# Graph message passing with sorted edges, node update and residual layer normalisation

A Trainium2 kernel in Tile, and a series of changes to it. Each change is traced through the code, then its result is given.

The kernel sorts edges by block of 128 destination nodes: masks and scans on VectorE and two matmuls give each edge a slot, and GpSimd scatters its record to `records` in DRAM. The node stage writes `table1`, the records come back into `slots` after all scatters, and a radial basis is computed in slices of `basis`. `edge_sums` gathers table rows per tile of 128 edges, multiplies them by a one-hot matrix on TensorE into PSUM, carries running sums between groups, and gathers each block's last sum. Between two such passes an update stage fills `table2`, and the end normalises each row into `out`. Tile orders the accesses to tiles, and `add_manual_dep` ties the reload of `slots` to the scatters.

## The inputs

The reference program's inputs, by name, type and shape:

~~~text
x: float32 [1250, 512]
src: int32 [40000]
dst: int32 [40000]
edge_attr_3: float32 [40000, 3]
edge_weight: float32 [40000]
L0_gnn_W1: float32 [128, 128]
L0_gnn_b1: float32 [128]
L0_gnn_W2: float32 [20, 384]
L0_gnn_b2: float32 [384]
L0_gnn_W3: float32 [128, 384]
L0_gnn_b3: float32 [384]
L0_gnn_U: float32 [128, 128]
L0_gnn_V: float32 [128, 128]
L0_gnn_Wu1: float32 [256, 128]
L0_gnn_bu1: float32 [128]
L0_gnn_Wu2: float32 [128, 384]
L0_gnn_bu2: float32 [384]
~~~

## The kernel

This version passes the check below.

~~~python
import math
from contextlib import ExitStack
import numpy as np
import concourse.bass as bass
import concourse.tile as tile
from concourse import mybir
from concourse._compat import with_exitstack
F32 = mybir.dt.float32
I32 = mybir.dt.int32
AF = mybir.ActivationFunctionType
ALU = mybir.AluOpType
AX = mybir.AxisListType
PSUM = bass.MemoryType.PSUM
P = 128
R_CUT = 1.4415
N_RBF = 20
EPS = 1e-05
REC = 8
FEAT = 32
GROUP = 4
MAGIC = 12582912.0
TWO_PI = float(np.nextafter(np.float32(2.0 * math.pi), np.float32(0.0)))
@with_exitstack
def gnn_resnorm(
    ctx: ExitStack,
    tc: tile.TileContext,
    x: bass.AP,
    src: bass.AP,
    dst: bass.AP,
    edge_attr: bass.AP,
    edge_weight: bass.AP,
    w1: bass.AP,
    b1: bass.AP,
    w2: bass.AP,
    b2: bass.AP,
    w3: bass.AP,
    b3: bass.AP,
    u: bass.AP,
    v: bass.AP,
    wu1: bass.AP,
    bu1: bass.AP,
    wu2: bass.AP,
    bu2: bass.AP,
    out: bass.AP,
):
    nc = tc.nc
    n_nodes, width = x.shape
    n_edges = src.shape[0]
    C = 128
    V = 3 * C
    NB = -(-n_nodes // P)
    tail = n_nodes - (NB - 1) * P
    EP = max(p for p in range(1, P + 1) if n_edges % p == 0)
    EJ = n_edges // EP
    NG = n_edges // (GROUP * P) + NB
    NT = NG * GROUP
    const = ctx.enter_context(tc.tile_pool(name="const", bufs=1))
    nodes = ctx.enter_context(tc.tile_pool(name="nodes", bufs=1))
    edges = ctx.enter_context(tc.tile_pool(name="edges", bufs=1))
    sort_scope = ctx.enter_context(ExitStack())
    sort_pool = sort_scope.enter_context(tc.tile_pool(name="sort", bufs=1))
    dst_i = sort_pool.tile([EP, EJ], I32)
    nc.sync.dma_start(dst_i, dst.rearrange("(p j) -> p j", p=EP))
    src_e = sort_pool.tile([EP, EJ], I32)
    nc.sync.dma_start(src_e, src.rearrange("(p j) -> p j", p=EP))
    attr_e = sort_pool.tile([EP, EJ, 3], F32)
    nc.sync.dma_start(attr_e, edge_attr.rearrange("(p j) k -> p j k", p=EP))
    weight_e = sort_pool.tile([EP, EJ], F32)
    nc.sync.dma_start(weight_e, edge_weight.rearrange("(p j) -> p j", p=EP))
    xt = nodes.tile([P, NB, width], F32)
    nc.vector.memset(xt[:, NB - 1, :], 0.0)
    nc.scalar.dma_start(
        xt[:, : NB - 1, :], x[: (NB - 1) * P, :].rearrange("(b p) f -> p b f", p=P)
    )
    nc.scalar.dma_start(xt[:tail, NB - 1, :], x[(NB - 1) * P :, :])
    def load(ap, shape, name):
        t = const.tile(shape, F32, name=name)
        nc.scalar.dma_start(t, ap)
        return t
    def rows(ap, first, count):
        return bass.AP(tensor=ap.tensor, offset=ap.offset + first, ap=[[0, P], [1, count]])
    w1_sb = load(w1, [C, C], "w1_sb")
    w3_sb = load(w3, [C, V], "w3_sb")
    b1_sb = load(b1.rearrange("(p o) -> p o", o=1), [C, 1], "b1_sb")
    b3_sb = load(rows(b3, 0, V), [P, V], "b3_sb")
    w2_sb = const.tile([P, V], F32)
    for i in range(GROUP):
        nc.scalar.dma_start(w2_sb[i * FEAT : i * FEAT + N_RBF, :], w2)
        nc.scalar.dma_start(
            w2_sb[i * FEAT + N_RBF : i * FEAT + N_RBF + 1, :], b2.rearrange("(o f) -> o f", o=1)
        )
    u_sb = load(u, [C, C], "u_sb")
    v_sb = load(v, [C, C], "v_sb")
    wu1_sb = load(wu1.rearrange("(h p) f -> p h f", p=C), [C, 2, C], "wu1_sb")
    bu1_sb = load(bu1.rearrange("(p o) -> p o", o=1), [C, 1], "bu1_sb")
    wu2_sb = const.tile([C, 2, C], F32)
    bu2_sb = const.tile([P, 2, C], F32)
    for h, first in ((0, 0), (1, 2 * C)):
        nc.scalar.dma_start(wu2_sb[:, h, :], wu2[:, first : first + C])
        nc.scalar.dma_start(bu2_sb[:, h, :], rows(bu2, first, C))
    diff = const.tile([P, P], I32)
    nc.gpsimd.iota(diff, pattern=[[1, P]], base=0, channel_multiplier=-1)
    ident = const.tile([P, P], F32)
    nc.vector.tensor_scalar(ident, diff, 0.0, None, op0=ALU.is_equal)
    before = const.tile([P, P], F32)
    nc.vector.tensor_scalar(before, diff, 0.0, None, op0=ALU.is_gt)
    ones = const.tile([P, EJ], F32)
    nc.vector.memset(ones, 1.0)
    lane = const.tile([P, P], F32)
    nc.gpsimd.iota(
        lane, pattern=[[1, P]], base=0, channel_multiplier=0, allow_small_or_imprecise_dtypes=True
    )
    group_no = const.tile([P, NG], F32)
    nc.gpsimd.iota(
        group_no, pattern=[[1, NG]], base=0, channel_multiplier=0,
        allow_small_or_imprecise_dtypes=True,
    )
    part = const.tile([P, 1], F32)
    nc.gpsimd.iota(
        part, pattern=[[0, 1]], base=0, channel_multiplier=1, allow_small_or_imprecise_dtypes=True
    )
    half_n = const.tile([P, N_RBF], F32)
    nc.gpsimd.iota(
        half_n, pattern=[[1, N_RBF]], base=1, channel_multiplier=0,
        allow_small_or_imprecise_dtypes=True,
    )
    nc.vector.tensor_scalar(half_n, half_n, 0.5, None, op0=ALU.mult)
    zeros = const.tile([P, width], F32)
    nc.vector.memset(zeros, 0.0)
    records = tc.dram_tile([P * NT, REC], F32, name="records")
    table1 = tc.dram_tile([NB * P, V + 2 * C], F32, name="table1")
    table2 = tc.dram_tile([NB * P, width], F32, name="table2")
    sums1 = tc.dram_tile([NG * P, width], F32, name="sums1")
    sums2 = tc.dram_tile([NG * P, width], F32, name="sums2")
    slots = edges.tile([P, NT, REC], F32)
    nc.gpsimd.memset(slots, 0.0)
    nc.gpsimd.memset(slots[:, :, 3], 1.0)
    nc.gpsimd.memset(slots[:, :, 4], -1.0)
    nc.sync.dma_start(records.rearrange("(p t) f -> p t f", t=NT), slots)
    blk_i = sort_pool.tile([EP, EJ], I32)
    nc.vector.tensor_scalar(blk_i, dst_i, 7, None, op0=ALU.logical_shift_right)
    low_i = sort_pool.tile([EP, EJ], I32)
    nc.vector.tensor_scalar(low_i, dst_i, P - 1, None, op0=ALU.bitwise_and)
    rec_e = sort_pool.tile([EP, EJ, REC], F32)
    nc.gpsimd.memset(rec_e[:, :, 6:8], 0.0)
    nc.gpsimd.tensor_copy(rec_e[:, :, 0:3], attr_e)
    nc.gpsimd.tensor_copy(rec_e[:, :, 3], weight_e)
    nc.gpsimd.tensor_copy(rec_e[:, :, 4], low_i)
    nc.gpsimd.tensor_copy(rec_e[:, :, 5], src_e)
    mine = sort_pool.tile([EP, NB, EJ], F32)
    upto = sort_pool.tile([EP, NB, EJ], F32)
    for b in range(NB):
        nc.vector.tensor_scalar(mine[:, b, :], blk_i, float(b), None, op0=ALU.is_equal)
        nc.vector.tensor_tensor_scan(
            upto[:, b, :], ones[:EP, :EJ], mine[:, b, :], 0.0, op0=ALU.mult, op1=ALU.add
        )
    total = sort_pool.tile([EP, NB], F32)
    nc.vector.tensor_copy(total, upto[:, :, EJ - 1])
    start = edges.tile([P, NB], F32)
    end = edges.tile([P, NB], F32)
    first = sort_pool.tile([EP, NB], F32)
    with tc.tile_pool(name="ps_sort", bufs=1, space=PSUM) as ps_sort:
        rows_before = ps_sort.tile([EP, NB], F32)
        nc.tensor.matmul(rows_before, before[:EP, :EP], total, start=True, stop=True)
        count = ps_sort.tile([P, NB], F32)
        nc.tensor.matmul(count, ones[:EP, :P], total, start=True, stop=True)
        groups_i = edges.tile([P, NB], I32)
        nc.vector.tensor_scalar(groups_i, count, float(GROUP * P - 1), None, op0=ALU.add)
        nc.vector.tensor_scalar(
            groups_i, groups_i, (GROUP * P).bit_length() - 1, None, op0=ALU.logical_shift_right
        )
        groups = edges.tile([P, NB], F32)
        nc.vector.tensor_scalar(groups, groups_i, 1.0, None, op0=ALU.max)
        nc.vector.tensor_tensor_scan(end, ones[:, :NB], groups, 0.0, op0=ALU.mult, op1=ALU.add)
        nc.vector.tensor_sub(start, end, groups)
        nc.vector.tensor_scalar(
            first, start[:EP, :], float(GROUP * P), -1.0, op0=ALU.mult, op1=ALU.add
        )
        nc.vector.tensor_add(first, first, rows_before)
    for b in range(NB):
        nc.vector.scalar_tensor_tensor(
            upto[:, b, :], upto[:, b, :], first[:, b : b + 1], mine[:, b, :],
            op0=ALU.add, op1=ALU.mult,
        )
    slot = sort_pool.tile([EP, EJ], F32)
    nc.vector.tensor_reduce(slot, upto.rearrange("p b j -> p j b"), AX.X, ALU.add)
    slot_i = sort_pool.tile([EP, EJ], I32)
    nc.vector.tensor_copy(slot_i, slot)
    tile_i = sort_pool.tile([EP, EJ], I32)
    nc.vector.tensor_scalar(tile_i, slot_i, 7, None, op0=ALU.logical_shift_right)
    lane_i = sort_pool.tile([EP, EJ], I32)
    nc.vector.tensor_scalar(lane_i, slot_i, P - 1, None, op0=ALU.bitwise_and)
    row_i = sort_pool.tile([EP, EJ], I32)
    nc.vector.scalar_tensor_tensor(row_i, lane_i, float(NT), tile_i, op0=ALU.mult, op1=ALU.add)
    scatters = []
    for j in range(EJ):
        st = nc.gpsimd.indirect_dma_start(
            out=records,
            out_offset=bass.IndirectOffsetOnAxis(ap=row_i[:, j : j + 1], axis=0),
            in_=rec_e[:, j, :],
            in_offset=None,
        )
        tc.declare_no_dep(st.ins, group="scatters", reason="each edge has a slot of its own")
        tc.add_to_no_dep_group("scatters", st.ins)
        scatters.append(st)
    keep = edges.tile([P, NG], F32)
    nc.vector.tensor_scalar(keep, group_no, start[:, 0:1], None, op0=ALU.not_equal)
    for b in range(1, NB):
        nc.vector.scalar_tensor_tensor(
            keep, group_no, start[:, b : b + 1], keep, op0=ALU.not_equal, op1=ALU.mult
        )
    last_f = edges.tile([P, NB], F32)
    nc.vector.tensor_scalar(last_f, end, -1.0, float(P), op0=ALU.add, op1=ALU.mult)
    last_i = edges.tile([P, NB], I32)
    nc.vector.tensor_scalar(last_i, last_f, part, None, op0=ALU.add)
    with tc.tile_pool(name="node1", bufs=1) as one, tc.tile_pool(
        name="node2", bufs=2
    ) as two, tc.tile_pool(name="ps_node", bufs=2, space=PSUM) as ps_node:
        s_t = one.tile([C, NB * P], F32)
        h_t = one.tile([C, NB * P], F32)
        for b0 in range(0, NB, 4):
            n = min(4, NB - b0)
            cols = slice(b0 * P, (b0 + n) * P)
            tp = ps_node.tile([P, 4 * P], F32)
            for b in range(n):
                nc.tensor.transpose(tp[:, b * P : (b + 1) * P], xt[:, b0 + b, V:], ident)
            nc.vector.tensor_copy(s_t[:, cols], tp[:, : n * P])
            hp = ps_node.tile([C, 4 * P], F32)
            nc.tensor.matmul(hp[:, : n * P], w1_sb, s_t[:, cols], start=True, stop=True)
            nc.scalar.activation(h_t[:, cols], hp[:, : n * P], AF.Silu, bias=b1_sb)
        for b in range(NB):
            pp = ps_node.tile([P, V], F32)
            nc.tensor.matmul(pp, h_t[:, b * P : (b + 1) * P], w3_sb, start=True, stop=True)
            s1 = two.tile([P, C], F32)
            nc.vector.tensor_add(s1, pp[:, :C], b3_sb[:, :C])
            row = two.tile([P, V + 2 * C], F32)
            nc.vector.tensor_mul(
                row[:, :V].rearrange("p (c k) -> p c k", k=3),
                xt[:, b, :V].rearrange("p (c k) -> p c k", k=3),
                s1[:, :, None].to_broadcast([P, C, 3]),
            )
            nc.vector.tensor_add(row[:, V:], pp[:, C:], b3_sb[:, C:])
            nc.sync.dma_start(table1[b * P : (b + 1) * P, :], row)
    sort_scope.close()
    got = nc.sync.dma_start(slots, records.rearrange("(p t) f -> p t f", t=NT))
    sync = mybir.DependencyInfo(mybir.DependencyClass.Sync, mybir.DependencyReason.DATA)
    for st in scatters:
        tc.add_manual_dep(got.ins, st.ins.name, sync, reason="it reads all edges' records")
    src_i = edges.tile([P, NT], I32)
    nc.vector.tensor_copy(src_i, slots[:, :, 5])
    basis = edges.tile([P, NT, FEAT], F32)
    nc.gpsimd.memset(basis[:, :, N_RBF:], 0.0)
    nc.gpsimd.memset(basis[:, :, N_RBF], 1.0)
    NQ = 8
    TQ = NT // NQ
    norm = 0.5 * math.sqrt(2.0 / R_CUT)
    with tc.tile_pool(name="rbf", bufs=2) as rbf:
        for q in range(NQ):
            ts = slice(q * TQ, (q + 1) * TQ)
            r = slots[:, ts, 3]
            ratio = rbf.tile([P, TQ], F32)
            nc.vector.tensor_scalar(ratio, r, 1.0 / R_CUT, 1.0, op0=ALU.mult, op1=ALU.min)
            turn = rbf.tile([P, TQ, N_RBF + 1], F32)
            nc.vector.tensor_mul(
                turn[:, :, :N_RBF],
                ratio[:, :, None].to_broadcast([P, TQ, N_RBF]),
                half_n[:, None, :].to_broadcast([P, TQ, N_RBF]),
            )
            nc.vector.tensor_scalar(
                turn[:, :, N_RBF], ratio, 0.5, 0.25, op0=ALU.mult, op1=ALU.add
            )
            whole = rbf.tile([P, TQ, N_RBF + 1], F32)
            nc.vector.tensor_scalar(whole, turn, MAGIC, MAGIC, op0=ALU.add, op1=ALU.subtract)
            nc.vector.tensor_sub(turn, turn, whole)
            wave = rbf.tile([P, TQ, N_RBF + 1], F32)
            nc.scalar.activation(wave, turn, AF.Sin, scale=TWO_PI)
            inv = rbf.tile([P, TQ], F32)
            nc.vector.reciprocal(inv, r)
            nc.vector.scalar_tensor_tensor(inv, r, R_CUT, inv, op0=ALU.is_lt, op1=ALU.mult)
            cut = rbf.tile([P, TQ], F32)
            nc.vector.tensor_scalar(
                cut, wave[:, :, N_RBF], norm, norm, op0=ALU.mult, op1=ALU.add
            )
            nc.vector.tensor_mul(cut, cut, inv)
            nc.vector.tensor_mul(
                basis[:, ts, :N_RBF],
                wave[:, :, :N_RBF],
                cut[:, :, None].to_broadcast([P, TQ, N_RBF]),
            )
    def edge_sums(table, sums, message, old, new, pool, ps_agg):
        wide = table.shape[1]
        running = zeros
        for g in range(NG):
            agg = ps_agg.tile([P, width], F32, name="agg")
            for i in range(GROUP):
                t = g * GROUP + i
                rows_t = pool.tile([P, wide], F32, name="rows_t", bufs=6)
                nc.gpsimd.indirect_dma_start(
                    out=rows_t,
                    out_offset=None,
                    in_=table,
                    in_offset=bass.IndirectOffsetOnAxis(ap=src_i[:, t : t + 1], axis=0),
                )
                hot = pool.tile([P, P], F32, name="hot", bufs=4)
                nc.vector.tensor_scalar(hot, lane, slots[:, t, 4:5], None, op0=ALU.is_equal)
                nc.tensor.matmul(
                    agg, hot, message(t, rows_t), start=(i == 0), stop=(i == GROUP - 1)
                )
            total_g = pool.tile([P, width], F32, name="total_g", bufs=4)
            nc.vector.scalar_tensor_tensor(
                total_g, running, keep[:, g : g + 1], agg, op0=ALU.mult, op1=ALU.add
            )
            nc.sync.dma_start(sums[g * P : (g + 1) * P, :], total_g)
            running = total_g
        for b in range(NB):
            block = pool.tile([P, width], F32, name="block", bufs=4)
            nc.gpsimd.indirect_dma_start(
                out=block,
                out_offset=None,
                in_=sums,
                in_offset=bass.IndirectOffsetOnAxis(ap=last_i[:, b : b + 1], axis=0),
            )
            nc.vector.tensor_add(new[:, b, :], old[:, b, :], block)
    x1 = nodes.tile([P, NB, width], F32)
    with tc.tile_pool(name="msg", bufs=3) as pool, tc.tile_pool(
        name="ps_agg", bufs=2, space=PSUM
    ) as ps_agg, tc.tile_pool(name="ps_eb", bufs=4, space=PSUM) as ps_eb, tc.tile_pool(
        name="ps_bt", bufs=2, space=PSUM
    ) as ps_bt:
        basis_t = {}
        def message1(t, rows_t):
            g, i = divmod(t, GROUP)
            if i == 0:
                tp = ps_bt.tile([P, P], F32, name="tp")
                nc.tensor.transpose(
                    tp, basis[:, t : t + GROUP, :].rearrange("p t f -> p (t f)"), ident
                )
                basis_t[g] = pool.tile([P, P], F32, name="basis_t")
                nc.scalar.copy(basis_t[g], tp)
            ks = slice(i * FEAT, i * FEAT + N_RBF + 1)
            eb = ps_eb.tile([P, V], F32, name="eb")
            nc.tensor.matmul(eb, basis_t[g][ks, :], w2_sb[ks, :], start=True, stop=True)
            msg = pool.tile([P, V + 2 * C], F32, name="msg")
            mv = msg[:, :V].rearrange("p (c k) -> p c k", k=3)
            nc.vector.tensor_mul(
                mv,
                rows_t[:, :V].rearrange("p (c k) -> p c k", k=3),
                eb[:, :C, None].to_broadcast([P, C, 3]),
            )
            nc.vector.tensor_mul(msg[:, V:], rows_t[:, V:], eb[:, C:])
            for k in range(3):
                nc.vector.scalar_tensor_tensor(
                    mv[:, :, k], msg[:, V + C :], slots[:, t, k : k + 1], mv[:, :, k],
                    op0=ALU.mult, op1=ALU.add,
                )
            return msg[:, : V + C]
        edge_sums(table1, sums1, message1, xt, x1, pool, ps_agg)
    with tc.tile_pool(name="upd1", bufs=1) as one, tc.tile_pool(
        name="upd2", bufs=2
    ) as two, tc.tile_pool(name="ps_upd", bufs=1, space=PSUM) as ps_upd:
        vu = one.tile([P, NB, V], F32)
        vv = one.tile([P, NB, V], F32)
        s_t = one.tile([C, NB, P], F32)
        length = one.tile([P, NB, C], F32)
        for b in range(NB):
            tp = ps_upd.tile([P, 4, P], F32, name="tp", bufs=2)
            for i in range(4):
                nc.tensor.transpose(tp[:, i, :], x1[:, b, i * C : (i + 1) * C], ident)
            x_t = two.tile([P, 3, P], F32)
            nc.vector.tensor_copy(x_t, tp[:, :3, :])
            nc.scalar.copy(s_t[:, b, :], tp[:, 3, :])
            vu_p = ps_upd.tile([P, 3, C], F32)
            vut_p = ps_upd.tile([C, 3, P], F32)
            for i in range(3):
                nc.tensor.matmul(vu_p[:, i, :], x_t[:, i, :], u_sb, start=True, stop=True)
            nc.tensor.matmul(
                vut_p.rearrange("p i n -> p (i n)"),
                u_sb, x_t.rearrange("p i n -> p (i n)"), start=True, stop=True,
            )
            nc.scalar.copy(vu[:, b, :], vu_p.rearrange("p i c -> p (i c)"))
            vu_t = two.tile([C, 3, P], F32)
            nc.vector.tensor_copy(vu_t, vut_p)
            vv_p = ps_upd.tile([P, 3, C], F32)
            for i in range(3):
                nc.tensor.matmul(vv_p[:, i, :], vu_t[:, i, :], v_sb, start=True, stop=True)
            vv_flat = vv_p.rearrange("p i c -> p (i c)")
            nc.scalar.copy(vv[:, b, :], vv_flat)
            square = two.tile([P, V], F32)
            nc.scalar.activation(square, vv_flat, AF.Square)
            nc.vector.tensor_reduce(
                length[:, b, :], square.rearrange("p (c k) -> p c k", k=3), AX.X, ALU.add
            )
        nc.scalar.activation(length, length, AF.Sqrt)
        for b in range(NB):
            np_ = ps_upd.tile([P, P], F32, name="tp", bufs=2)
            nc.tensor.transpose(np_, length[:, b, :], ident)
            n_t = two.tile([C, P], F32)
            nc.vector.tensor_copy(n_t, np_)
            hp = ps_upd.tile([C, P], F32)
            nc.tensor.matmul(hp, wu1_sb[:, 0, :], n_t, start=True, stop=False)
            nc.tensor.matmul(hp, wu1_sb[:, 1, :], s_t[:, b, :], start=False, stop=True)
            h_t = two.tile([C, P], F32)
            nc.scalar.activation(h_t, hp, AF.Silu, bias=bu1_sb)
            sp = ps_upd.tile([P, 2, C], F32)
            nc.tensor.matmul(
                sp.rearrange("p h c -> p (h c)"),
                h_t, wu2_sb.rearrange("p h c -> p (h c)"), start=True, stop=True,
            )
            s13 = two.tile([P, 2, C], F32)
            nc.vector.tensor_add(s13, sp, bu2_sb)
            row = two.tile([P, width], F32)
            nc.vector.tensor_mul(
                row[:, :V].rearrange("p (c k) -> p c k", k=3),
                vu[:, b, :].rearrange("p (c k) -> p c k", k=3),
                s13[:, 0, :, None].to_broadcast([P, C, 3]),
            )
            prod = two.tile([P, V], F32)
            nc.vector.tensor_mul(prod, row[:, :V], vv[:, b, :])
            dot = two.tile([P, C], F32)
            nc.vector.tensor_reduce(
                dot, prod.rearrange("p (c k) -> p c k", k=3), AX.X, ALU.add
            )
            nc.vector.tensor_add(row[:, V:], dot, s13[:, 1, :])
            nc.sync.dma_start(table2[b * P : (b + 1) * P, :], row)
    with tc.tile_pool(name="fin", bufs=3) as pool, tc.tile_pool(
        name="ps_fin", bufs=2, space=PSUM
    ) as ps_agg:
        nc.vector.tensor_add(xt, xt, x1)
        edge_sums(table2, sums2, lambda t, rows_t: rows_t, xt, x1, pool, ps_agg)
        stats = pool.tile([P, NB, 6], F32, bufs=1)
        moments = pool.tile([P, NB, 2], F32, bufs=1)
        for b in range(NB):
            nc.vector.bn_stats(stats[:, b, :], x1[:, b, :])
            nc.vector.bn_aggr(moments[:, b, :], stats[:, b, :])
        scale = pool.tile([P, NB], F32, bufs=1)
        nc.vector.tensor_scalar(scale, moments[:, :, 1], EPS, None, op0=ALU.add)
        nc.scalar.activation(scale, scale, AF.Sqrt)
        nc.vector.reciprocal(scale, scale)
        for b in range(NB):
            y = pool.tile([P, width], F32)
            nc.vector.tensor_scalar(
                y, x1[:, b, :], moments[:, b, 0:1], scale[:, b : b + 1],
                op0=ALU.subtract, op1=ALU.mult,
            )
            n = P if b < NB - 1 else tail
            nc.sync.dma_start(out[b * P : b * P + n, :], y[:n, :])
_INS = [
    "x", "src", "dst", "edge_attr_3", "edge_weight",
    "L0_gnn_W1", "L0_gnn_b1", "L0_gnn_W2", "L0_gnn_b2", "L0_gnn_W3", "L0_gnn_b3",
    "L0_gnn_U", "L0_gnn_V", "L0_gnn_Wu1", "L0_gnn_bu1", "L0_gnn_Wu2", "L0_gnn_bu2",
]
_OUTS = [((1250, 512), "float32")]
def kernel(**inputs):
    import concourse.bacc as bacc
    from concourse.bass_utils import run_bass_kernel_spmd
    nc = bacc.Bacc("TRN2", target_bir_lowering=False, num_devices=1)
    arrays, args = {}, []
    for name in _INS:
        a = np.ascontiguousarray(inputs[name])
        arrays[f"in_{name}_dram"] = a
        args.append(
            nc.dram_tensor(
                f"in_{name}_dram", a.shape, mybir.dt.from_np(a.dtype), kind="ExternalInput"
            ).ap()
        )
    for i, (shape, dtype) in enumerate(_OUTS):
        args.append(
            nc.dram_tensor(
                f"out_{i}_dram", shape, mybir.dt.from_np(np.dtype(dtype)), kind="ExternalOutput"
            ).ap()
        )
    with tile.TileContext(nc) as tc:
        gnn_resnorm(tc, *args)
    r = run_bass_kernel_spmd(nc, [arrays], core_ids=[0])
    return r.results[0]["out_0_dram"]
~~~

## The check

Each version is built for the chip and then run in the instruction-level simulator with its race detector on. The run must end, and the outputs must be finite and agree with the reference within bounds. A version can fail by a data race (a PSUM bank conflict among them), a semaphore race, a deadlock, NaN or inf, wrong values, a read of memory that it has not written, or a refusal by the build. The simulator fills memory that was never written with NaN and refuses most reads of bytes that still belong to an earlier tile. Tile gives a tile its slot at its first write; tiles of one tag take their slots in the order in which the code first writes them, while other ready work may be reordered; a deadlock over slots is found when the kernel is built.

## Change 1, to the kernel above

~~~diff
--- before.py
+++ after.py
@@ -235,9 +235,9 @@
             nc.vector.tensor_add(s1, pp[:, :C], b3_sb[:, :C])
             row = two.tile([P, V + 2 * C], F32)
             nc.vector.tensor_mul(
-                row[:, :V].rearrange("p (c k) -> p c k", k=3),
-                xt[:, b, :V].rearrange("p (c k) -> p c k", k=3),
-                s1[:, :, None].to_broadcast([P, C, 3]),
+                row[:, :V].rearrange("p (k c) -> p k c", k=3),
+                xt[:, b, :V].rearrange("p (c k) -> p k c", k=3),
+                s1[:, None, :].to_broadcast([P, 3, C]),
             )
             nc.vector.tensor_add(row[:, V:], pp[:, C:], b3_sb[:, C:])
             nc.sync.dma_start(table1[b * P : (b + 1) * P, :], row)
~~~

The change makes the node stage write the first `V` columns of `row`, and so of `table1`, component by component instead of channel by channel. Two things are to be checked: whether the rearranged views of `row`, `xt` and `s1` pair the same channel and component in every element, and whether `message1` and the later addition to `xt` read those columns in the order in which `row` holds them.

`row[:, :V]` is viewed as `p (k c) -> p k c`, so element (k, c) lies at column 128k + c. The view of `xt` takes column 3c + k for the same pair, and `s1[:, None, :]` supplies channel c. Each product pairs a channel with its own component, and `table1` now keeps channel c, component k at column 128k + c.

`edge_sums` gathers these rows into `rows_t`, and `message1` still reads `rows_t[:, :V].rearrange("p (c k) -> p c k", k=3)`, which takes column 3c + k as channel c, component k. The two orders meet only where 128k + c = 3c + k, at columns 0 and 383 of 384. Column 1, for example, holds channel 1, component 0, yet it is multiplied by `eb` of channel 0 and joined to the direction term of component 1.

`nc.vector.tensor_add(new[:, b, :], old[:, b, :], block)` then adds column to column, so that product lands on channel 0, component 1 of `x1`. `length` and `dot` are built from these columns, so scalar columns of `out` are wrong as well.

Verdict: it gives wrong values.

Result: the version gave wrong values.

~~~text
output 0 (1250, 512): relative error 1.184e+00 (under 2e-2 is asked for); farthest at (1235, 500): 14.670979499816895 for -6.092355251312256
~~~

## Change 2, to the kernel above

~~~diff
--- before.py
+++ after.py
@@ -83,11 +83,13 @@
     w3_sb = load(w3, [C, V], "w3_sb")
     b1_sb = load(b1.rearrange("(p o) -> p o", o=1), [C, 1], "b1_sb")
     b3_sb = load(rows(b3, 0, V), [P, V], "b3_sb")
-    w2_sb = const.tile([P, V], F32)
+    w2_sb = const.tile([P, GROUP, V], F32)
+    nc.vector.memset(w2_sb, 0.0)
     for i in range(GROUP):
-        nc.scalar.dma_start(w2_sb[i * FEAT : i * FEAT + N_RBF, :], w2)
+        nc.scalar.dma_start(w2_sb[i * FEAT : i * FEAT + N_RBF, i, :], w2)
         nc.scalar.dma_start(
-            w2_sb[i * FEAT + N_RBF : i * FEAT + N_RBF + 1, :], b2.rearrange("(o f) -> o f", o=1)
+            w2_sb[i * FEAT + N_RBF : i * FEAT + N_RBF + 1, i, :],
+            b2.rearrange("(o f) -> o f", o=1),
         )
     u_sb = load(u, [C, C], "u_sb")
     v_sb = load(v, [C, C], "v_sb")
@@ -235,9 +237,9 @@
             nc.vector.tensor_add(s1, pp[:, :C], b3_sb[:, :C])
             row = two.tile([P, V + 2 * C], F32)
             nc.vector.tensor_mul(
-                row[:, :V].rearrange("p (c k) -> p c k", k=3),
-                xt[:, b, :V].rearrange("p (c k) -> p c k", k=3),
-                s1[:, :, None].to_broadcast([P, C, 3]),
+                row[:, :V].rearrange("p (k c) -> p k c", k=3),
+                xt[:, b, :V].rearrange("p (c k) -> p k c", k=3),
+                s1[:, None, :].to_broadcast([P, 3, C]),
             )
             nc.vector.tensor_add(row[:, V:], pp[:, C:], b3_sb[:, C:])
             nc.sync.dma_start(table1[b * P : (b + 1) * P, :], row)
@@ -287,7 +289,7 @@
                 wave[:, :, :N_RBF],
                 cut[:, :, None].to_broadcast([P, TQ, N_RBF]),
             )
-    def edge_sums(table, sums, message, old, new, pool, ps_agg):
+    def edge_sums(table, sums, message, add, pool, ps_agg):
         wide = table.shape[1]
         running = zeros
         for g in range(NG):
@@ -320,7 +322,7 @@
                 in_=sums,
                 in_offset=bass.IndirectOffsetOnAxis(ap=last_i[:, b : b + 1], axis=0),
             )
-            nc.vector.tensor_add(new[:, b, :], old[:, b, :], block)
+            add(b, block)
     x1 = nodes.tile([P, NB, width], F32)
     with tc.tile_pool(name="msg", bufs=3) as pool, tc.tile_pool(
         name="ps_agg", bufs=2, space=PSUM
@@ -337,24 +339,30 @@
                 )
                 basis_t[g] = pool.tile([P, P], F32, name="basis_t")
                 nc.scalar.copy(basis_t[g], tp)
-            ks = slice(i * FEAT, i * FEAT + N_RBF + 1)
             eb = ps_eb.tile([P, V], F32, name="eb")
-            nc.tensor.matmul(eb, basis_t[g][ks, :], w2_sb[ks, :], start=True, stop=True)
+            nc.tensor.matmul(eb, basis_t[g], w2_sb[:, i, :], start=True, stop=True)
             msg = pool.tile([P, V + 2 * C], F32, name="msg")
-            mv = msg[:, :V].rearrange("p (c k) -> p c k", k=3)
+            mv = msg[:, :V].rearrange("p (k c) -> p k c", k=3)
             nc.vector.tensor_mul(
                 mv,
-                rows_t[:, :V].rearrange("p (c k) -> p c k", k=3),
-                eb[:, :C, None].to_broadcast([P, C, 3]),
+                rows_t[:, :V].rearrange("p (k c) -> p k c", k=3),
+                eb[:, None, :C].to_broadcast([P, 3, C]),
             )
             nc.vector.tensor_mul(msg[:, V:], rows_t[:, V:], eb[:, C:])
             for k in range(3):
                 nc.vector.scalar_tensor_tensor(
-                    mv[:, :, k], msg[:, V + C :], slots[:, t, k : k + 1], mv[:, :, k],
+                    mv[:, k, :], msg[:, V + C :], slots[:, t, k : k + 1], mv[:, k, :],
                     op0=ALU.mult, op1=ALU.add,
                 )
             return msg[:, : V + C]
-        edge_sums(table1, sums1, message1, xt, x1, pool, ps_agg)
+        def add1(b, block):
+            nc.vector.tensor_add(
+                x1[:, b, :V].rearrange("p (c k) -> p k c", k=3),
+                xt[:, b, :V].rearrange("p (c k) -> p k c", k=3),
+                block[:, :V].rearrange("p (k c) -> p k c", k=3),
+            )
+            nc.vector.tensor_add(x1[:, b, V:], xt[:, b, V:], block[:, V:])
+        edge_sums(table1, sums1, message1, add1, pool, ps_agg)
     with tc.tile_pool(name="upd1", bufs=1) as one, tc.tile_pool(
         name="upd2", bufs=2
     ) as two, tc.tile_pool(name="ps_upd", bufs=1, space=PSUM) as ps_upd:
@@ -426,7 +434,9 @@
         name="ps_fin", bufs=2, space=PSUM
     ) as ps_agg:
         nc.vector.tensor_add(xt, xt, x1)
-        edge_sums(table2, sums2, lambda t, rows_t: rows_t, xt, x1, pool, ps_agg)
+        def add2(b, block):
+            nc.vector.tensor_add(x1[:, b, :], xt[:, b, :], block)
+        edge_sums(table2, sums2, lambda t, rows_t: rows_t, add2, pool, ps_agg)
         stats = pool.tile([P, NB, 6], F32, bufs=1)
         moments = pool.tile([P, NB, 2], F32, bufs=1)
         for b in range(NB):
~~~

The change gives `w2_sb` a zero-padded copy per group member, contracts over all of `basis_t[g]`, and carries the vector part of the first message pass component by component. Two things are to be checked: whether every term outside member `i`'s rows adds exactly zero to `eb`, and whether `row`, `message1` and `add1` agree on the column order until `x1` is written.

`nc.vector.memset(w2_sb, 0.0)` writes all 128 partitions and all four column blocks, and Tile orders it before the DMAs into the same tile. The DMAs of member `i` fill only partitions 32i to 32i + 20 of block `i`, so `w2_sb[:, i, :]` is zero on the other 107. The matching rows of `basis_t[g]` are finite: columns 21 to 31 of `basis` are memset to 0.0, column 20 to 1.0, and an unused slot holds distance 1.0. An edge with a non-finite basis would already spoil a whole `agg` through `hot` in the kernel above. Finite times zero adds exactly zero, and `eb` keeps member `i`'s 21 terms.

`row` puts channel c, component k, from `xt` column 3c + k, at column 128k + c. In `message1`, `mv[k, c]` is that same column of `rows_t` times `eb` of channel c, and `mv[:, k, :]` gains the direction term of component k. `add1` reads `block` at 128k + c and writes `x1` at 3c + k; columns from `V` up are added straight. `table2` stays channel by channel, and `add2` adds it unpermuted.

Verdict: it passes the check.

Result: the version passed the check.

## Change 3, on top of change 2

~~~diff
--- before.py
+++ after.py
@@ -237,9 +237,9 @@
             nc.vector.tensor_add(s1, pp[:, :C], b3_sb[:, :C])
             row = two.tile([P, V + 2 * C], F32)
             nc.vector.tensor_mul(
-                row[:, :V].rearrange("p (k c) -> p k c", k=3),
-                xt[:, b, :V].rearrange("p (c k) -> p k c", k=3),
-                s1[:, None, :].to_broadcast([P, 3, C]),
+                row[:, :V].rearrange("p (c k) -> p c k", k=3),
+                xt[:, b, :V].rearrange("p (c k) -> p c k", k=3),
+                s1[:, :, None].to_broadcast([P, C, 3]),
             )
             nc.vector.tensor_add(row[:, V:], pp[:, C:], b3_sb[:, C:])
             nc.sync.dma_start(table1[b * P : (b + 1) * P, :], row)
~~~

The change makes the node stage write the first `V` columns of `row` channel by channel again, leaving `message1` and `add1` as they are. Two things are to be checked: whether `message1` reads the first `V` columns of `rows_t` in the order in which `row` stored them in `table1`, and whether `add1` puts each column of `block` on its own channel and component of `x1`.

`row[:, :V]` is written through `p (c k) -> p c k`, so `table1` keeps channel c, component k at column 3c + k. `message1`, unchanged from the version it starts from, reads `rows_t[:, :V].rearrange("p (k c) -> p k c", k=3)` and takes column 128k + c as component k of channel c. These positions coincide only at columns 0 and 383 of 384. Column 1 was written for channel 0, component 1; `message1` multiplies it by `eb` of channel 1 and treats it as component 0.

`add1` takes column 128k + c of `block` to column 3c + k of `x1`. That suits the order of `msg`, so the direction term from `slots[:, t, k : k + 1]` arrives where it belongs. The gathered product does not: what was stored for channel 0, component 1 is added to `x1` column 3, which is channel 1, component 0.

The scalar columns of `msg` are still right in this pass, but the update stage builds `length`, `dot` and `table2` from the scrambled vector columns, and the second pass carries the error into every kind of column of `out`.

Verdict: it gives wrong values.

Result: the version gave wrong values.

~~~text
output 0 (1250, 512): relative error 1.200e+00 (under 2e-2 is asked for); farthest at (103, 500): -10.238946914672852 for 12.637764930725098
~~~

## Change 4, to the kernel above

~~~diff
--- before.py
+++ after.py
@@ -251,7 +251,7 @@
     basis = edges.tile([P, NT, FEAT], F32)
     nc.gpsimd.memset(basis[:, :, N_RBF:], 0.0)
     nc.gpsimd.memset(basis[:, :, N_RBF], 1.0)
-    NQ = 8
+    NQ = 4
     TQ = NT // NQ
     norm = 0.5 * math.sqrt(2.0 / R_CUT)
     with tc.tile_pool(name="rbf", bufs=2) as rbf:
~~~

The change sets `NQ` to 4 instead of 8, so the radial basis is computed in half as many passes over twice as many columns each. Two things are to be checked: whether four slices of `TQ` columns cover all `NT` columns of `basis`, and whether both buffers of each larger `rbf` tile fit in SBUF beside the pools open at that point.

`NT = NG * GROUP` with `GROUP = 4`, so `TQ = NT // NQ` is `NG` with no remainder. The four slices run from 0 to 4·NG = `NT` without a gap, each writes `basis[:, ts, :N_RBF]`, and the two memsets write columns 20 to 31 for all `NT`. Every element of `basis` is written.

One set of `rbf` tiles has three of NG floats and three of 21·NG, or 264·NG bytes; two buffers make 528·NG, plus at most 372 bytes of padding to 32. Before `rbf` opens, `node1`, `node2` and `sort_pool` are closed; they had fitted together beside `const`, `nodes` and `edges`. With `NB` = 10, `node1` holds 10,240 bytes and `node2` 6,144. `sort_pool` holds at least 164 bytes per `EJ`: 40 in ten word tiles, 12 in `attr_e`, 32 in `rec_e`, 80 in `mine` and `upto`. `EP` is at most 128 and there are at least 512·(NG − 10) edges, so `EJ` is at least 4·(NG − 10). The released space is at least 656·NG + 9,824 bytes, which exceeds what `rbf` takes.

Verdict: it passes the check.

Result: the version passed the check.
